# Shorter setup: first-batch statistics staged through idle work buffers, chirp arithmetic batched, column tables moved to ScalarE and GpSimd

A Trainium2 kernel in raw Bass, reviewed for correctness before it was run.

## The reference

~~~python
import numpy as np
import jax
import jax.numpy as jnp
def _softmax(x, axis=-1):
    return jax.nn.softmax(x, axis=axis)
def _gelu(x):
    return jax.nn.gelu(x, approximate=True)
def _silu(x):
    return jax.nn.silu(x)
def _sigmoid(x):
    return jax.nn.sigmoid(x)
def _layernorm(x, axis=-1, eps=1e-5):
    m = jnp.mean(x, axis=axis, keepdims=True)
    v = jnp.var(x, axis=axis, keepdims=True)
    return (x - m) / jnp.sqrt(v + eps)
def _scatter_add(tgt, idx, src, axis=0):
    return tgt.at[idx].add(src)
def _segment_sum(src, seg, n):
    return jax.ops.segment_sum(src, seg, n)
kernel_name = 'mk_conv_preact_d2_conv_nchw32_f63137'
def setup_inputs(seed: int = 0):
    np.random.seed(seed)
    _w = jnp.asarray
    def _rec_inputs():
        import jax
        import jax.numpy as jnp
        _gk = jax.random.key(seed)
        x = 7.22e-05 + 1 * jax.random.normal(jax.random.fold_in(_gk, 1), (4, 32, 256, 256), jnp.float32)
        return x
    x = _rec_inputs()
    def _L0_conv_setup():
        import jax, jax.numpy as jnp
        import numpy as np
        PI = np.pi
        EPS_A = 0.0001
        def _frft_1d(x, a):
            a = jnp.clip(a, EPS_A, 2.0 - EPS_A)
            N = x.shape[-1]
            x = jnp.fft.ifftshift(x, axes=-1)
            alpha = a * PI / 2.0
            tan_a2 = jnp.tan(a * PI / 4.0)
            sin_a = jnp.sin(alpha)
            n = jnp.arange(N, dtype=jnp.float32) - N // 2
            c1 = jnp.exp(-1j * PI * n ** 2 * tan_a2 / N)
            c2 = jnp.exp(-1j * PI * n ** 2 / (N * sin_a))
            y = jnp.fft.ifft(jnp.fft.fft(x * c1, axis=-1) * c2, axis=-1)
            y = y * c1 / jnp.sqrt(jnp.abs(sin_a) + 1e-12)
            return jnp.fft.fftshift(y, axes=-1)
        def _frft2d(x, ax, ay):
            y = _frft_1d(x, ay)
            y = jnp.swapaxes(_frft_1d(jnp.swapaxes(y, -1, -2), ax), -1, -2)
            return y
        key = jax.random.key(seed)
        kx, = jax.random.split(key, 1)
        B, C, H, W = (4, 32, 256, 256)
        x = jax.random.normal(kx, (B, C, H, W), dtype=jnp.float32)
        alpha = jnp.float32(0.5)
        w = jnp.zeros((C, 2 * C), dtype=jnp.float32)
        w = w.at[jnp.arange(C), jnp.arange(C)].set(1.0)
        return {'x': x, 'alpha': alpha, 'w': w}
    _L0_conv_all = _L0_conv_setup()
    _L0_conv_in = {k: v for k, v in _L0_conv_all.items() if k in ('alpha', 'w', )}
    del _L0_conv_all
    def _L1_conv_setup():
        import jax, jax.numpy as jnp
        import numpy as np
        key = jax.random.key(seed)
        k1, k2 = jax.random.split(key)
        x = jax.random.normal(k1, (8, 32, 252, 252), dtype=jnp.float32)
        weight = jax.random.normal(k2, (32, 32, 5, 5), dtype=jnp.float32)
        return {'x': x, 'weight': weight}
    _L1_conv_all = _L1_conv_setup()
    _L1_conv_in = {k: v for k, v in _L1_conv_all.items() if k in ('weight', )}
    del _L1_conv_all
    return {
        "x": x,
        "L0_conv_alpha": _L0_conv_in["alpha"],
        "L0_conv_w": _L0_conv_in["w"],
        "L1_conv_weight": _L1_conv_in["weight"],
    }
def reference(x, L0_conv_alpha, L0_conv_w, L1_conv_weight):
    import jax
    import jax.numpy as jnp
    def _L0_conv_ref(x, alpha, w):
        import jax, jax.numpy as jnp
        import numpy as np
        PI = np.pi
        EPS_A = 0.0001
        def _frft_1d(x, a):
            a = jnp.clip(a, EPS_A, 2.0 - EPS_A)
            N = x.shape[-1]
            x = jnp.fft.ifftshift(x, axes=-1)
            alpha = a * PI / 2.0
            tan_a2 = jnp.tan(a * PI / 4.0)
            sin_a = jnp.sin(alpha)
            n = jnp.arange(N, dtype=jnp.float32) - N // 2
            c1 = jnp.exp(-1j * PI * n ** 2 * tan_a2 / N)
            c2 = jnp.exp(-1j * PI * n ** 2 / (N * sin_a))
            y = jnp.fft.ifft(jnp.fft.fft(x * c1, axis=-1) * c2, axis=-1)
            y = y * c1 / jnp.sqrt(jnp.abs(sin_a) + 1e-12)
            return jnp.fft.fftshift(y, axes=-1)
        def _frft2d(x, ax, ay):
            y = _frft_1d(x, ay)
            y = jnp.swapaxes(_frft_1d(jnp.swapaxes(y, -1, -2), ax), -1, -2)
            return y
        Xc = x.astype(jnp.complex64)
        Y = _frft2d(Xc, alpha, alpha)
        out = jnp.concatenate([jnp.abs(Y), jnp.angle(Y) / PI], axis=1)
        out = jnp.einsum('oc,bchw->bohw', w, out)
        return out.astype(x.dtype)
    def _L1_conv_ref(x, weight):
        import jax, jax.numpy as jnp
        import numpy as np
        k = weight.shape[-1]
        p = k // 2
        xp = jnp.pad(x, ((0, 0), (0, 0), (p, p), (p, p)), mode='reflect')
        H, W = (xp.shape[-2], xp.shape[-1])
        wp = jnp.zeros((weight.shape[0], weight.shape[1], H, W), dtype=x.dtype)
        wp = wp.at[:, :, :k, :k].set(weight)
        shift = -k // 2
        wp = jnp.roll(wp, shift=(shift, shift), axis=(-2, -1))
        x_fft = jnp.fft.fft2(xp)
        w_fft = jnp.fft.fft2(wp)
        out_fft = jnp.einsum('bihw,oihw->bohw', x_fft, w_fft)
        out = jnp.fft.ifft2(out_fft).real
        return out[:, :, p:-p, p:-p]
    def _gn(v, G=16, eps=1e-5):
        B_, C_, H_, W_ = v.shape
        g = v.reshape(B_, G, C_ // G, H_, W_)
        m = jnp.mean(g, axis=(2, 3, 4), keepdims=True)
        s = jnp.var(g, axis=(2, 3, 4), keepdims=True)
        return ((g - m) / jnp.sqrt(s + eps)).reshape(v.shape)
    def _ln_c(v, eps=1e-6):
        m = jnp.mean(v, axis=1, keepdims=True)
        s = jnp.var(v, axis=1, keepdims=True)
        return (v - m) / jnp.sqrt(s + eps)
    def _ln_t(v, eps=1e-5):
        m = jnp.mean(v, axis=-1, keepdims=True)
        s = jnp.var(v, axis=-1, keepdims=True)
        return (v - m) / jnp.sqrt(s + eps)
    def _to_tokens(v):
        B_, C_, H_, W_ = v.shape
        return v.reshape(B_, C_, H_ * W_).transpose(0, 2, 1)
    def _from_tokens(t, like):
        B_, C_, H_, W_ = like.shape
        return t.transpose(0, 2, 1).reshape(B_, C_, H_, W_)
    x = x + _L0_conv_ref(_gn(x), L0_conv_alpha, L0_conv_w)
    x = x + _L1_conv_ref(_gn(x), L1_conv_weight)
    return x
_drawn_inputs = setup_inputs
def setup_inputs(seed=0):
    import zlib
    import numpy as np
    out = dict(_drawn_inputs(seed))
    spreads = {}
    factors = {}
    for name, (base, spread) in spreads.items():
        noise = np.random.default_rng([zlib.crc32(name.encode()), seed]).standard_normal(out[name].shape)
        drawn = base * np.exp(spread * noise) if base else spread * noise
        out[name] = jnp.asarray(drawn.astype(out[name].dtype))
    for name, factor in factors.items():
        out[name] = (out[name] * factor).astype(out[name].dtype)
    return out
~~~

## The kernel before

This version passed the check below.

Parts that the change does not touch are left out, as marked.

~~~python
from contextlib import ExitStack
import numpy as np
import concourse.bass as bass
from concourse import mybir
P = 128
F32 = mybir.dt.float32
F16 = mybir.dt.float16
I32 = mybir.dt.int32
ALU = mybir.AluOpType
ACT = mybir.ActivationFunctionType
AX_X = mybir.AxisListType.X
PI = float(np.float32(np.pi))
PI_LOW = float(np.pi - np.float64(np.float32(np.pi)))
HALF_PI = float(np.float32(np.pi / 2))
HALF_PI_LOW = float(np.pi / 2 - np.float64(np.float32(np.pi / 2)))
TWO_PI_A = 6.28125
TWO_PI_B = float(np.float32(2 * np.pi - TWO_PI_A))
TWO_PI_C = float(np.float32(2 * np.pi - TWO_PI_A - np.float64(np.float32(2 * np.pi - TWO_PI_A))))
ROUND = 12582912.0
X_SCALE = 64.0
G_SCALE = 4096.0
EPS = 1e-5
def frft_conv_kernel(nc, x, alpha, grid_sq, dft_cos, dft_sin, mix_w, conv_w, tap, quad_mean, out, x1_dram):
    B, C, H, W = x.shape
    Q = P // C
    NPAIR = C // 2
    NB = H // P
    EW, OW = W // 2 + 1, W // 2 - 1
    NBLK = H // Q + 1
    NUNIT = NBLK // 2 + 1
    HALF = NUNIT // 2
    ROWS = (HALF * 2 * Q, HALF * 2 * Q + Q)
    RMAX = ROWS[1]
    EXT = H + 4
    WP = W + 4
    KT = 5
    NOUT = H // Q // 2
    AHEAD = 3
    LINKS1 = 10
    LINKS2 = 14
    CB = 5
    assert P == Q * C and NB == 2 and NBLK == 65 and NUNIT == 33 and NOUT == 2 * HALF
    with ExitStack() as ctx:
        def sb(name, shape, dt=F32):
            return ctx.enter_context(nc.sbuf_tensor(name, shape, dt))
        psum = ctx.enter_context(nc.psum_tensor("psum", [P, 8, 512], F32))
        arena = sb("arena", [P, 8 * RMAX * C // 2])
        Zflat = arena[:, :].bitcast(F16).rearrange("p (l n) -> p l n", l=8)
        Z = arena[:, :].bitcast(F16).rearrange("p (t k r c) -> p t k r c", t=2, k=4, c=C)
# ... lines 50 to 80 left out
        outs = sb("outs", [P, 2, 2, W])
        ang_s = sb("ang_s", [P, 3, 3])
        sc = sb("sc", [P, 16])
        bst1 = sb("bst1", [P, C, 6])
        mv1 = sb("mv1", [P, NPAIR, 2])
        gn1 = sb("gn1", [P, 6, NPAIR])
        bst2 = sb("bst2", [P, NBLK, 6])
        gn2 = sb("gn2", [P, 16])
        wmax = sb("wmax", [P, 3])
        names = """consts_in setup_p setup_v setup_a setup_mm g_ready mid_in link raw_in0 raw_in1 norm_done raw_n raw_hi raw_lo
            s1_mm s1_free z_hi zmid_in s2_mm y_free odd_done sq_done sum_done r_done d_done rec_done u_done at_done
            sgn_done ang_done mix_mm x1_done st2_done res_in0 res_in1 res_in2 res_in3 x1_out0 x1_out1 x1_out2 x1_out3
            st_in0 st_in1 st1_done st1_v st1_p st1_a gn2_v gn2_p gn2_a w_in w_ready link1 link2
            xc_in xc_pad xc_n xc_hi xc_lo cv_mm cv_free cv_out0 cv_out1""".split()
        S = {n: ctx.enter_context(nc.semaphore(n)) for n in names}
        raw_in = [S["raw_in0"], S["raw_in1"]]
        res_in = [S[f"res_in{i}"] for i in range(4)]
        x1_out = [S[f"x1_out{i}"] for i in range(4)]
        st_in = [S["st_in0"], S["st_in1"]]
        cv_out = [S["cv_out0"], S["cv_out1"]]
        x_rows = x.rearrange("b c (k p) w -> b p c k w", p=P)
        x_stat = x.rearrange("b c (p r) w -> b p c (r w)", p=P)
        sums1 = psum[:, 5, 192:192 + 2 * NPAIR]
        sums1_sq = psum[:, 5, 224:224 + NPAIR]
        sums2 = psum[:, 5, 240:244]
        def rows_of(s, n):
            return psum[:, 2 * s:2 * s + 2, :].rearrange("p j (i r) -> p (j i) r", i=2)[:, :, 0:n]
        PRIME = {"raw_n": 2, "raw_lo": 2, "s1_free": 4, "y_free": 2, "cv_free": 2, "cv_out0": 64, "cv_out1": 64,
                 "st1_done": 2, "xc_lo": 1, "w_ready": 1, "x1_out0": 16, "x1_out1": 16, "x1_out2": 16, "x1_out3": 16}
        def wait(eng, name, n):
            eng.wait_ge(S[name], n + PRIME.get(name, 0))
        class Pair:
# ... lines 113 to 150 left out
            batch(0, False, True)
            with eng.Fori(1, B - 1) as b:
                batch(b, True, True)
            batch(B - 1, True, False)
            last_conv()
        def after(hf):
            if hf.h == 0:
                return Half(hf.b, 1, hf.conv, hf.stats)
            return Half(hf.b + 1, 0, True, True) if hf.stats else None
        block = ctx.enter_context(nc.Block())
        @block.sync
        def _(sp):
            sp.dma_start(grid[:, 0, :], grid_sq).then_inc(S["consts_in"], 16)
            sp.dma_start(sc[:, 0:1], alpha.to_broadcast([P, 1])).then_inc(S["consts_in"], 16)
            sp.dma_start(dft[:, 0, :, :], dft_cos.rearrange("(k p) m -> p k m", p=P)).then_inc(S["consts_in"], 16)
            sp.dma_start(dft[:, 1, :, :], dft_sin.rearrange("(k p) m -> p k m", p=P)).then_inc(S["consts_in"], 16)
            sp.dma_start(mixw[:, :, :], mix_w).then_inc(S["consts_in"], 16)
            sp.dma_start(tapm[:, :, :], tap).then_inc(S["consts_in"], 16)
            sp.dma_start(quadm[:, :], quad_mean).then_inc(S["consts_in"], 16)
            sp.dma_start(convw_raw[:, :, :, :], conv_w).then_inc(S["w_in"], 16)
            def load_stats(b, p):
                wait(sp, "st1_done", b * C + 2 * p)
                for k in range(2):
                    sp.dma_start(stat_in[:, k, :], x_stat[bass.ds(b, 1), :, bass.ds(2 * p + k, 1), :]
                                 .rearrange("b p c n -> (b p) (c n)")).then_inc(st_in[k], 16)
            def load_raw(hf, g, k, free=False):
                if not free:
                    wait(sp, "raw_n", hf.pairs + g - 1)
                sp.dma_start(raw[:, k, :, :, :], x_rows[bass.ds(hf.b, 1), :, bass.ds(2 * g, 2), :, :]
                             .rearrange("b p c k w -> (b p) c k w")).then_inc(raw_in[k], 16)
            with sp.Fori(0, NPAIR) as p:
                load_stats(0, p)
            sp.wait_ge(S["g_ready"], 2)
            sp.wait_ge(S["setup_p"], 1)
            for r, (t, im) in enumerate(((0, 0), (0, 0), (1, 0), (0, 1), (0, 1), (1, 1))):
                first = neg_mid[0:1, t, :] if im else Grow[0:1, t, 1, 0, 1:1 + EW]
                second = Grow[0:1, t, 1, 0 if im else 1, 1:1 + EW]
                sp.dma_start(Gmid[r:r + 1, 0:EW], first).then_inc(S["mid_in"], 16)
                sp.dma_start(Gmid[r:r + 1, EW:2 * EW], second).then_inc(S["mid_in"], 16)
            def load_res(hf, u, s):
                b, h = hf.b, hf.h
                per = 9 if s == 0 else 8
                wait(sp, f"x1_out{s}", b * (16 * per) + 64 * h + 4 * (u - s))
                for q in range(Q):
                    row = 8 * u + (q - 1 + 8 * HALF * h)
# ... lines 196 to 204 left out
            def load_chunk(cb, e):
                wait(sp, "xc_lo", cb * HALF + e)
                sp.dma_start(x1t[:, :, 1:1 + W], x1_dram[bass.ds(cb, 1), :, bass.ds(4 * e, CB), :]
                             .rearrange("b p j w -> (b p) j w")).then_inc(S["xc_in"], 16)
            def store_out(cb, p, k):
                wait(sp, "cv_free", cb * NOUT + p + 1)
                for q in range(Q):
                    sp.dma_start(out[bass.ds(cb, 1), :, bass.ds(8 * p + q, 2, step=4), :]
                                 .rearrange("b c r w -> (b c) r w"), outs[C * q:C * q + C, k, :, :])\
                      .then_inc(cv_out[k], 16)
            def start_conv(cb):
                for s in range(4):
                    wait(sp, f"x1_out{s}", (cb + 1) * (16 * (9 if s == 0 else 8)))
                load_chunk(cb, 0)
            def pre(hf):
# ... lines 220 to 224 left out
            def half(hf):
# ... lines 226 to 236 left out
                def step(u, s, pair):
# ... lines 238 to 244 left out
                    if hf.has(u - 3):
                        v, t, m = u - 3, (s + 1) % 4, hf.blocks(u - 3)
                        sp.wait_ge(S["x1_done"], hf.first + v + 1)
                        sp.dma_start(x1_dram[bass.ds(b, 1), :, bass.ds(2 * v + 2 * HALF * hf.h, m), :]
                                     .rearrange("b p j w -> (b p) j w"), res[:, t, 0:m, :]).then_inc(x1_out[t], 16)
# ... lines 250 to 254 left out
            def last():
# ... lines 256 to 262 left out
                for k in range(2):
                    wait(sp, f"cv_out{k}", B * HALF * 64)
            pre(Half(0, 0, False, True))
            for k in range(4):
                ahead(Half(0, 0, False, True), k)
            batches(sp, half, last)
        @block.gpsimd
        def _(pool):
            for name, n in PRIME.items():
                pool.sem_inc(S[name], n)
            nc.gpsimd.memset(Zmid[:, :], 0.0)
            nc.gpsimd.memset(Gmid[:, :], 0.0).then_inc(S["setup_p"], 1)
            def pair_lo(hf, g, k):
                pool.wait_ge(S["raw_hi"], hf.pairs + g + 1)
                nc.gpsimd.tensor_tensor(split[:, k, 1], fold[:, k % 2], split[:, k, 0], ALU.subtract)\
                    .then_inc(S["raw_lo"], 1)
            def ahead(hf, k):
                if hf and k < 2:
                    pair_lo(hf, k, k)
            def chunk_lo(cb, e, k):
                pool.wait_ge(S["xc_hi"], cb * HALF + e + 1)
                nc.gpsimd.tensor_tensor(conv_in[:, k, 1], x1t[:, :, :], conv_in[:, k, 0], ALU.subtract)\
                    .then_inc(S["xc_lo"], 1)
            def half(hf):
# ... lines 287 to 293 left out
                def step(u, s, pair):
                    if hf.has(u):
                        n = hf.blocks(u)
                        pool.wait_ge(S["sq_done"], hf.first + u + 1)
                        nc.gpsimd.tensor_tensor(sq[:, s % 2, 0, 0:n], sq[:, s % 2, 0, 0:n], sq[:, s % 2, 1, 0:n], ALU.add)\
                            .then_inc(S["sum_done"], 1)
                    if hf.has(u - 1):
                        v, t, m = u - 1, (s + 3) % 4, hf.blocks(u - 1)
                        pool.wait_ge(S["rec_done"], hf.first + v + 1)
                        nc.gpsimd.tensor_tensor(ang[:, t, 0:m], trf[:, t, 0:m, 0, :], sq[:, t % 2, 0, 0:m], ALU.mult)\
                            .then_inc(S["u_done"], 1)
                    if hf.has(u):
                        pool.wait_ge(S["r_done"], hf.first + u + 1)
                        nc.gpsimd.tensor_tensor(sq[:, s % 2, 0, 0:n], sq[:, s % 2, 1, 0:n], mag[:, s, 0:n], ALU.add)\
                            .then_inc(S["d_done"], 1)
# ... lines 309 to 319 left out
                ahead(Half(0, 0, False, True), k)
            batches(pool, half, last)
        @block.scalar
        def _(act):
            A = nc.scalar
            act.wait_ge(S["setup_v"], 1)
            A.activation(grid[:, 0, :], grid[:, 1, :], ACT.Sin).then_inc(S["setup_a"], 1)
            act.wait_ge(S["setup_v"], 2)
            A.activation(grid[:, 1, :], grid[:, 1, :], ACT.Sin).then_inc(S["setup_a"], 1)
            def root_of_variance1(b):
                act.wait_ge(S["st1_v"], b * 3 + 3)
                A.activation(gn1[:, 3, :], gn1[:, 1, :], ACT.Sqrt).then_inc(S["st1_a"], 1)
            def root_of_variance2(cb):
                act.wait_ge(S["gn2_v"], cb * 4 + 3)
                A.activation(gn2[:, 5:6], gn2[:, 4:5], ACT.Sqrt).then_inc(S["gn2_a"], 1)
            def pair_hi(hf, g, k):
                wait(act, "raw_n", hf.pairs + g + 1)
                A.copy(split[:, k, 0], fold[:, k % 2]).then_inc(S["raw_hi"], 1)
            def normalise(hf, g, k):
                act.wait_ge(S["link1"], (hf.b + 1) * LINKS1)
                act.wait_ge(raw_in[k], (hf.pairs + g) * 8 + (16 - 8 * k))
                for c in range(2):
                    A.activation(raw[:, k, c], raw[:, k, c], ACT.Identity, bias=gn1[:, 5, bass.ds(g, 1)],
                                 scale=gn1[:, 4, bass.ds(g, 1)]).then_inc(S["norm_done"], 1)
            def chunk_hi(cb, e, k):
                act.wait_ge(S["xc_n"], cb * HALF + e + 1)
                A.copy(conv_in[:, k, 0], x1t[:, :, :]).then_inc(S["xc_hi"], 1)
            def rows_out(cb, p, k, before):
                act.wait_ge(S["cv_mm"], cb * NOUT + p + 1)
                wait(act, f"cv_out{k}", cb * (HALF * 64) + before * 64)
                A.activation(outs[:, k, :, :], psum[:, 6 + k, :].rearrange("p (j w) -> p j w", j=2),
                             ACT.Identity, bias=gn2[:, 8:9], scale=gn2[:, 9:10]).then_inc(S["cv_free"], 1)
            def ahead(hf, k):
                if hf and k == 0:
# ... lines 354 to 360 left out
            def half(hf):
                def product_hi(c, s):
                    act.wait_ge(S["s1_mm"], hf.chans + c + 1)
                    A.activation(Z[:, 0, :, 0:hf.rows, bass.ds(c, 1)].rearrange("p k r c -> p k (r c)"),
                                 rows_of(s, hf.rows), ACT.Copy, scale=1.0 / G_SCALE).then_inc(S["z_hi"], 1)
                def pair(g, k):
                    for e in range(2):
# ... lines 368 to 386 left out
                def step(u, s, pair):
                    if hf.has(u):
                        n = hf.blocks(u)
                        act.wait_ge(S["s2_mm"], hf.first + u + 1)
                        k = 2 * (s % 2)
                        A.copy(odd[:, s % 2, 0:n, :], psum[:, k:k + n, 2 * EW:512])
                        A.copy(trf[:, s, 0:n, :, 0:EW:EW - 1], psum[:, k:k + n, 0:2 * EW]
                               .rearrange("p j (i w) -> p j i w", i=2)[:, :, :, 0:EW:EW - 1]).then_inc(S["odd_done"], 1)
                    if hf.has(u - 2):
                        v, t, m = u - 2, (s + 2) % 4, hf.blocks(u - 2)
                        act.wait_ge(S["u_done"], hf.first + v + 1)
                        A.activation(ang[:, t, 0:m], ang[:, t, 0:m], ACT.Arctan).then_inc(S["at_done"], 1)
                        A.activation(trf[:, t, 0:m, 1, :], trf[:, t, 0:m, 1, :], ACT.Sign).then_inc(S["sgn_done"], 1)
                    if hf.has(u):
                        wait(act, "y_free", hf.first + u + 1)
                        A.activation(sq[:, s % 2, 0, 0:n], trf[:, s, 0:n, 0, :], ACT.Square)
                        A.activation(sq[:, s % 2, 1, 0:n], trf[:, s, 0:n, 1, :], ACT.Square).then_inc(S["sq_done"], 1)
                        act.wait_ge(S["sum_done"], hf.first + u + 1)
                        A.activation(mag[:, s, 0:n], sq[:, s % 2, 0, 0:n], ACT.Sqrt, bias=tiny[:, 0:1])
                        A.activation(sq[:, s % 2, 1, 0:n], trf[:, s, 0:n, 1, :], ACT.Abs).then_inc(S["r_done"], 1)
                    e = hf.next_chunk(pair)
                    if e is not None:
# ... lines 409 to 429 left out
            batches(act, half, last)
        @block.vector
        def _(dve):
            V = nc.vector
            chain = [0]
            def link(ins):
                chain[0] += 1
                ins.then_inc(S["link"], 1)
                dve.wait_ge(S["link"], chain[0])
            V.memset(ones[:, :], 1.0 / P)
            V.memset(tiny[:, :], 2.0 ** -60)
            dve.wait_ge(S["consts_in"], 16 * 7)
            a = sc[:, 1:2]
            link(V.tensor_scalar(a, sc[:, 0:1], float(np.float32(1e-4)), float(np.float32(2.0 - 1e-4)), ALU.max, ALU.min))
            y, z, acc = ang_s[:, 0, :], ang_s[:, 1, :], ang_s[:, 2, :]
            link(V.tensor_scalar(sc[:, 2:3], a, PI, None, ALU.mult))
            link(V.tensor_scalar(y[:, 0:1], sc[:, 2:3], 0.5, None, ALU.mult))
            link(V.tensor_scalar(y[:, 1:2], sc[:, 2:3], 0.25, None, ALU.mult))
            link(V.tensor_scalar(y[:, 2:3], y[:, 1:2], -1.0, HALF_PI, ALU.mult, ALU.add))
# ... lines 449 to 476 left out
            for part in (TWO_PI_A, TWO_PI_B, TWO_PI_C):
                link(V.scalar_tensor_tensor(th, kk, -part, th, ALU.mult, ALU.add))
            V.tensor_scalar(kk, th, 3.1415925, -3.1415925, ALU.min, ALU.max).then_inc(S["setup_v"], 1)
            dve.wait_ge(S["setup_a"], 1)
            dve.wait_ge(S["setup_v"], 1)
            link(V.scalar_tensor_tensor(kk, kk, -1.0, kk, ALU.mult, ALU.max))
            V.tensor_scalar(kk, kk, -1.0, HALF_PI, ALU.mult, ALU.add).then_inc(S["setup_v"], 1)
            dve.wait_ge(S["setup_a"], 2)
            sin_, cos_ = th, kk
            link(V.tensor_scalar(sc[:, 10:12], sin_[:, 2:4], -1.0, None, ALU.mult))
            for t in range(2):
                for k in range(2):
                    V.tensor_scalar(kern[:, t, k, 0:256], dft[:, t, k, :], cos_[:, 2 + k:3 + k], None, ALU.mult)
                    ins = V.tensor_scalar(kern[:, t, k, 256:512], dft[:, t, k, :], sc[:, 10 + k:11 + k], None, ALU.mult)
            ins.then_inc(S["g_ready"], 1)
            link(V.tensor_scalar(sc[:, 12:14], cos_[:, 0:2], G_SCALE / W, None, ALU.mult))
            link(V.tensor_scalar(sc[:, 14:16], sin_[:, 0:2], G_SCALE / W, None, ALU.mult))
            dve.wait_ge(S["setup_mm"], 1)
            rc, rs = cos_[:, 4:260], sin_[:, 4:260]
            for j in range(3):
                cr, ci = psum[:, j, 0:256], psum[:, j, 256:512]
                cp, sp_ = sc[:, 12 + j // 2:13 + j // 2], sc[:, 14 + j // 2:15 + j // 2]
                t0, t1, ur, ui = (part_tmp[:, 4 * j + n, :] for n in range(4))
                link(V.tensor_scalar(t0, cr, cp, None, ALU.mult))
                link(V.scalar_tensor_tensor(ur, ci, sp_, t0, ALU.mult, ALU.add))
                link(V.tensor_scalar(t1, cr, sp_, None, ALU.mult))
                link(V.scalar_tensor_tensor(ui, ci, cp, t1, ALU.mult, ALU.subtract))
                gr, gi = parts[:, j, 0:256], parts[:, j, 256:512]
                link(V.tensor_tensor(t0, ur, rc, ALU.mult))
                link(V.tensor_tensor(t1, ui, rs, ALU.mult))
                link(V.tensor_tensor(gr, t0, t1, ALU.add))
                link(V.tensor_tensor(t0, ui, rc, ALU.mult))
                link(V.tensor_tensor(t1, ur, rs, ALU.mult))
                link(V.tensor_tensor(gi, t0, t1, ALU.subtract))
            link(V.tensor_tensor(g_sum, parts[:, 0, :], parts[:, 1, :], ALU.add))
            for j, full in ((0, g_sum), (1, parts[:, 2, :])):
                f = full.rearrange("p (i n) -> p i n", i=2)
                link(V.tensor_copy(Grow[:, 0, j, :, 1:1 + H], f))
                link(V.tensor_tensor(Grow[:, 1, j, :, 1:1 + H], f, Grow[:, 0, j, :, 1:1 + H], ALU.subtract))
            for to, of in ((0, 2), (H + 1, H - 1), (H + 2, H - 2), (H + 3, 3)):
                for t in range(2):
                    V.tensor_copy(Grow[:, t, :, :, to:to + 1], Grow[:, t, :, :, of:of + 1])
            for base, first, n, j in ((0, 0, EW, 0), (3 * EW, 1, OW, 1)):
                f = parts[:, j, :].rearrange("p (i n) -> p i n", i=2)[:, :, first:first + n]
                hi = Gcol[:, 0, base + n:base + 3 * n].rearrange("p (i n) -> p i n", i=2)
                lo = Gcol[:, 1, base + n:base + 3 * n].rearrange("p (i n) -> p i n", i=2)
                link(V.tensor_copy(hi, f))
                link(V.tensor_tensor(lo, f, hi, ALU.subtract))
                for t in range(2):
                    link(V.tensor_scalar(Gcol[:, t, base:base + n], Gcol[:, t, base + 2 * n:base + 3 * n], -1.0, None,
                                         ALU.mult))
            V.tensor_scalar(neg_mid[0:1, :, :], Grow[0:1, :, 1, 1, 1:1 + EW], -1.0, None, ALU.mult)\
                .then_inc(S["g_ready"], 1)
            def pair_stats(b, p):
                for k in range(2):
                    dve.wait_ge(st_in[k], b * (16 * NPAIR) + 16 * p + 16)
                    V.bn_stats(bst1[:, bass.ds(2 * p + k, 1), :].rearrange("p c s -> p (c s)"), stat_in[:, k, :])\
                        .then_inc(S["st1_done"], 1)
            def link1(ins, b, n):
                ins.then_inc(S["link1"], 1)
                dve.wait_ge(S["link1"], b * LINKS1 + n)
            mean, var, w0, w1 = (gn1[:, n, :] for n in range(4))
            def spread1(b):
                dve.wait_ge(S["st1_done"], (b + 1) * C + PRIME["st1_done"])
                V.memset(gn1[:, 2:4, :], 0.0)
                for g in range(NPAIR):
                    ins = V.bn_aggr(mv1[:, g, :], bst1[:, 2 * g:2 * g + 2, :].rearrange("p c s -> p (c s)"))
                ins.then_inc(S["st1_v"], 1)
            def mean1(b):
                dve.wait_ge(S["st1_p"], b * 2 + 1)
# ... lines 547 to 555 left out
                dve.wait_ge(S["st1_v"], b * 3 + 3)
                link1(V.reciprocal(w0, w1), b, 3)
                link1(V.tensor_tensor(w0, w0, var, ALU.mult), b, 4)
                link1(V.tensor_tensor(w0, w0, w1, ALU.add), b, 5)
                link1(V.tensor_scalar(w0, w0, 0.5, None, ALU.mult), b, 6)
                link1(V.reciprocal(w0, w0), b, 7)
                link1(V.tensor_scalar(gn1[:, 4, :], w0, X_SCALE, None, ALU.mult), b, 8)
                link1(V.tensor_tensor(w0, mean, gn1[:, 4, :], ALU.mult), b, 9)
                V.tensor_scalar(gn1[:, 5, :], w0, -1.0, None, ALU.mult).then_inc(S["link1"], 1)
            with dve.Fori(0, NPAIR) as p:
                pair_stats(0, p)
            spread1(0)
            mean1(0)
            scale1(0)
            def link2(ins, b, n):
                ins.then_inc(S["link2"], 1)
                dve.wait_ge(S["link2"], b * LINKS2 + n)
            def fold_pair(hf, g, k):
                wait(dve, "raw_lo", hf.pairs + g - 1)
                for c in range(2):
                    dve.wait_ge(S["norm_done"], 2 * hf.pairs + 2 * g + (c + 1))
                    a = raw[:, k, c]
                    V.tensor_tensor(fold[:, k, 0, c, :, 1:P], a[:, :, 1:P], a[:, :, W - 1:P:-1], ALU.add)
                    V.tensor_tensor(fold[:, k, 1, c, :, 1:P], a[:, :, 1:P], a[:, :, W - 1:P:-1], ALU.subtract)
                a = raw[:, k].rearrange("p c k w -> p (c k) w")
                e = fold[:, k].rearrange("p f c k w -> p f (c k) w")
                V.tensor_copy(e[:, :, :, 0].rearrange("p f n -> p n f"), a[:, :, 0:P + 1:P]).then_inc(S["raw_n"], 1)
            def ahead(hf, k):
                if hf and k in (0, 1, 3):
                    fold_pair(hf, k - k // 3, (0, 1, None, 0)[k])
            def normalise_x1(cb, e):
                dve.wait_ge(S["xc_in"], (cb * HALF + e + 1) * 16)
                V.tensor_scalar(x1t[:, :, 1:1 + W], x1t[:, :, 1:1 + W], gn2[:, 11:12], gn2[:, 12:13],
                                ALU.mult, ALU.add).then_inc(S["xc_pad"], 1)
                dve.wait_ge(S["xc_pad"], cb * HALF + e + 1)
                V.tensor_copy(x1t[:, :, 0:1], x1t[:, :, 2:3])
# ... lines 592 to 637 left out
            def half(hf):
# ... lines 639 to 665 left out
                def step(u, s, pair):
                    if hf.has(u):
                        n, k = hf.blocks(u), 2 * (s % 2)
                        dve.wait_ge(S["odd_done"], hf.first + u + 1)
                        ev = psum[:, k:k + n, 0:2 * EW].rearrange("p j (i w) -> p j i w", i=2)[:, :, :, 1:EW - 1]
                        od = odd[:, s % 2, 0:n, :].rearrange("p j (i w) -> p j i w", i=2)
                        V.tensor_tensor(trf[:, s, 0:n, :, 1:EW - 1], ev, od, ALU.add)
                        V.tensor_tensor(trf[:, s, 0:n, :, W - 1:EW - 1:-1], ev, od, ALU.subtract).then_inc(S["y_free"], 1)
                    if hf.has(u - 1):
                        v, t, m = u - 1, (s + 3) % 4, hf.blocks(u - 1)
                        d = sq[:, t % 2, 0, 0:m]
                        dve.wait_ge(S["d_done"], hf.first + v + 1)
                        V.reciprocal(d, d).then_inc(S["rec_done"], 1)
                    if hf.has(u - 2):
                        v, t, m = u - 2, (s + 2) % 4, hf.blocks(u - 2)
                        dve.wait_ge(S["sgn_done"], hf.first + v + 1)
                        V.scalar_tensor_tensor(ang[:, t, 0:m], ang[:, t, 0:m], float(np.pi / 4), trf[:, t, 0:m, 1, :],
                                               ALU.subtract, ALU.mult).then_inc(S["ang_done"], 1)
                    if hf.has(u - 3):
                        v, t, m = u - 3, (s + 1) % 4, hf.blocks(u - 3)
                        per = 9 if t == 0 else 8
                        dve.wait_ge(S["mix_mm"], hf.first + v + 1)
                        if isinstance(v, int):
                            dve.wait_ge(res_in[t], b * (64 * per) + 256 * hf.h + 64 * (v // 4 + 1))
                        else:
                            dve.wait_ge(res_in[t], b * (64 * per) + 256 * hf.h + 16 * v + (64 - 16 * t))
                        V.tensor_tensor(res[:, t, 0:m, :], psum[:, 4 + t % 2, 0:256 * m].rearrange("p (j w) -> p j w", j=m),
                                        res[:, t, 0:m, :], ALU.add).then_inc(S["x1_done"], 1)
                        dve.wait_ge(S["x1_done"], hf.first + v + 1)
                        for e in range(m):
                            V.bn_stats(bst2[:, bass.ds(2 * v + (e + 2 * HALF * hf.h), 1), :].rearrange("p c s -> p (c s)"),
# ... lines 697 to 704 left out
                        (spread1, mean1, scale1)[k](b + 1)
                walk(dve, step, hf.n, start, lambda k: ahead(after(hf), k))
            def last():
                for part in (spread2, mean2, var2, scale2, factor2):
                    part(B - 1)
                normalise_x1(B - 1, 0)
                weights(B - 1)
                with dve.Fori(1, HALF) as e:
                    normalise_x1(B - 1, e)
            dve.wait_ge(S["w_in"], 16)
            V.tensor_copy(middle[:, :, :], convw_raw[:, :, 3, :])
            link(V.tensor_reduce(wmax[:, 2:3], convw_raw[:, :, :, :], mybir.AxisListType.XYZ, ALU.min))
            link(V.tensor_reduce(wmax[:, 0:1], convw_raw[:, :, :, :], mybir.AxisListType.XYZ, ALU.max))
            link(V.scalar_tensor_tensor(wmax[:, 0:1], wmax[:, 2:3], -1.0, wmax[:, 0:1], ALU.mult, ALU.max))
            for k in range(4):
                ahead(Half(0, 0, False, True), k)
            batches(dve, half, last)
        @block.tensor
        def _(pe):
            T = nc.tensor
            pe.wait_ge(S["g_ready"], 1)
            for j, r, tables in ((0, 0, (0,)), (1, 0, (1,)), (2, 1, (0, 1))):
                terms = [(t, k) for t in tables for k in range(2)]
                for t, k in terms:
                    ins = T.matmul(psum[:, j, :], dft[:, t, k, P * r:P * r + P], kern[:, t, k, :],
                                   start=(t, k) == terms[0], stop=(t, k) == terms[-1])
            ins.then_inc(S["setup_mm"], 1)
            def sum1(b, n):
                pe.wait_ge(S["st1_v"], b * 3 + (n + 1))
                if n == 0:
                    T.matmul(sums1, ones[:, :], mv1[:, :, :].rearrange("p g s -> p (g s)"), start=True, stop=True)\
# ... lines 736 to 738 left out
            def sum2(cb, n):
                pe.wait_ge(S["gn2_v"], cb * 4 + (1, 2, 4)[n])
                to, by, of = ((sums2[:, 0:2], quadm, gn2[:, 0:2]), (sums2[:, 2:3], quadm, gn2[:, 7:8]),
                              (sums2[:, 3:4], ones, wmax[:, 1:2]))[n]
                T.matmul(to, by[:, :], of, start=True, stop=True).then_inc(S["gn2_p"], 1)
            def sum2_read(cb, n):
                name, value = (("link2", cb * LINKS2 + 2), ("gn2_v", cb * 4 + 3), ("link2", cb * LINKS2 + 12))[n]
                pe.wait_ge(S[name], value)
            def conv_pair(cb, p, chunk, k, j):
                wait(pe, "cv_free", cb * NOUT + p - 1)
                wait(pe, "w_ready", cb * 2 + 2)
                wait(pe, "xc_lo", cb * HALF + chunk + 1)
                n = 0
                for kb in range(2):
                    for kx in range(KT):
                        for xt, wt in ((0, 0), (1, 0), (0, 1)):
# ... lines 755 to 757 left out
                            n += 1
                ins.then_inc(S["cv_mm"], 1)
            def half(hf):
                b, R = hf.b, hf.rows
                first_row = ROWS[0] * hf.h
                def channel(c, k, e, sums=None):
                    s = (2 * k + e) % 4
                    wait(pe, "s1_free", hf.chans + c - 3)
                    first = not isinstance(hf.first, int) or hf.first > 0
                    if first and s == 0:
                        wait(pe, "y_free", hf.first)
                    if first and s == 2:
                        pe.wait_ge(S["x1_done"], hf.first)
                    if s == 3 and hf.conv:
                        wait(pe, "cv_free", (b - 1) * NOUT + HALF * hf.h)
                    if sums is not None:
                        sum2(b - 1, sums)
                    for f in range(2):
# ... lines 776 to 778 left out
                        for kb in range(NB):
                            for xt, gt in ((0, 0), (0, 1), (1, 0)):
# ... lines 781 to 783 left out
                                n += 1
                    ins.then_inc(S["s1_mm"], 1)
                pe.wait_ge(S["g_ready"], 2)
                def rows_pair(g, k, sums=None):
                    wait(pe, "raw_lo", hf.pairs + g + 1)
                    for e in range(2):
                        channel(2 * g + e, k, e, None if e else sums)
                turns = 2 if hf.h == 0 and hf.conv else 0
                for g in range(4 * turns):
                    rows_pair(g, g % 4, {3: 0, 5: 1, 7: 2}.get(g))
                with pe.Fori(turns, NPAIR // 4) as i:
                    for k in range(4):
                        rows_pair(4 * i + k, k)
                def transform(u, s, n):
                    if isinstance(u, int) and u == 0:
                        pe.wait_ge(S["mid_in"], 192)
                        pe.wait_ge(S["zmid_in"], (b * 2 + hf.h + 1) * 96)
                    wait(pe, "y_free", hf.first + u - 1)
                    for j in range(n):
                        cols = bass.ds((2 * u + j) * P, P)
                        for f, base, w, at in ((0, 0, EW, 0), (1, 3 * EW, OW, 2 * EW)):
                            dst = psum[:, 2 * (s % 2) + j, at:at + 2 * w]
                            m = 0
                            for ri in range(2):
                                for zt, gt in ((0, 0), (0, 1), (1, 0)):
# ... lines 809 to 812 left out
                            if f == 0:
                                ins = T.matmul(dst, Zmid[:, cols], Gmid[:, :], start=False, stop=True)
                    ins.then_inc(S["s2_mm"], 1)
                def mix(u, s, n):
                    pe.wait_ge(S["ang_done"], hf.first + u + 1)
                    dst = psum[:, 4 + s % 2, 0:256 * n]
                    T.matmul(dst, mixw[:, 0, :], mag[:, s, 0:n].rearrange("p j w -> p (j w)"), start=True, stop=False)
                    T.matmul(dst, mixw[:, 1, :], ang[:, s, 0:n].rearrange("p j w -> p (j w)"),
                             start=False, stop=True).then_inc(S["mix_mm"], 1)
                def step(u, s, pair):
                    if isinstance(u, int) and u == 0:
                        wait(pe, "s1_free", hf.chans + C)
                    if pair is not None and hf.conv:
                        conv_pair(b - 1, pair.p + HALF * hf.h, pair.c + HALF // 2 * hf.h, pair.k, pair.j)
# ... lines 827 to 834 left out
            def last():
                wait(pe, "cv_free", (B - 1) * NOUT)
                for n in range(3):
                    sum2(B - 1, n)
# ... lines 839 to 845 left out
def kernel(**inputs):
# ... lines 847 to 850 left out
    B, C, H, W = x.shape
    Q = P // C
    w0 = np.asarray(inputs["L0_conv_w"])
    w1 = np.asarray(inputs["L1_conv_weight"])
    KT = w1.shape[-1]
# ... lines 856 to 873 left out
    grid_sq = np.concatenate([pos.reshape(2, P).T, frq.reshape(2, P).T, np.tile(pos, (P, 1))], axis=1).astype(np.float32)
# ... lines 875 to 881 left out
    args = [nc.dram_tensor(k, a.shape, f32, kind="ExternalInput").ap() for k, a in arrays.items()]
    args.append(nc.dram_tensor("out", x.shape, f32, kind="ExternalOutput").ap())
    args.append(nc.dram_tensor("x1_dram", (B, P, H // Q + 1, W), f32, kind="Internal").ap())
# ... lines 885 to 888 left out
~~~

## The change

The change shortens the serial setup before the first transform. The first batch's statistics arrive as eight four-channel DMAs, double-buffered in the two halves of the idle `trf` buffer, and VectorE fits their `bn_stats` around its other setup work. The kernel-table arithmetic is regrouped so that one `link` covers a round of independent operations. The column tables `Gcol` are built by ScalarE (high halves and negated parts) and GpSimd (low halves), in parallel with VectorE's row tables, and TensorE waits for them on `gcol_ready`.

~~~diff
--- before.py
+++ after.py
@@ -86,9 +86,9 @@
         gn1 = sb("gn1", [P, 6, NPAIR])
         bst2 = sb("bst2", [P, NBLK, 6])
         gn2 = sb("gn2", [P, 16])
         wmax = sb("wmax", [P, 3])
-        names = """consts_in setup_p setup_v setup_a setup_mm g_ready mid_in link raw_in0 raw_in1 norm_done raw_n raw_hi raw_lo
+        names = """consts_in first_in0 first_in1 parts_done gcol_hi gcol_lo gcol_ready setup_p setup_v setup_a setup_mm g_ready mid_in link raw_in0 raw_in1 norm_done raw_n raw_hi raw_lo
             s1_mm s1_free z_hi zmid_in s2_mm y_free odd_done sq_done sum_done r_done d_done rec_done u_done at_done
             sgn_done ang_done mix_mm x1_done st2_done res_in0 res_in1 res_in2 res_in3 x1_out0 x1_out1 x1_out2 x1_out3
             st_in0 st_in1 st1_done st1_v st1_p st1_a gn2_v gn2_p gn2_a w_in w_ready link1 link2
             xc_in xc_pad xc_n xc_hi xc_lo cv_mm cv_free cv_out0 cv_out1""".split()
@@ -96,8 +96,9 @@
         raw_in = [S["raw_in0"], S["raw_in1"]]
         res_in = [S[f"res_in{i}"] for i in range(4)]
         x1_out = [S[f"x1_out{i}"] for i in range(4)]
         st_in = [S["st_in0"], S["st_in1"]]
+        first_in = [S["first_in0"], S["first_in1"]]
         cv_out = [S["cv_out0"], S["cv_out1"]]
         x_rows = x.rearrange("b c (k p) w -> b p c k w", p=P)
         x_stat = x.rearrange("b c (p r) w -> b p c (r w)", p=P)
         sums1 = psum[:, 5, 192:192 + 2 * NPAIR]
@@ -156,8 +157,18 @@
         def after(hf):
             if hf.h == 0:
                 return Half(hf.b, 1, hf.conv, hf.stats)
             return Half(hf.b + 1, 0, True, True) if hf.stats else None
+        GCOL = ((0, 0, EW), (3 * EW, 1, OW))
+        def gcol_part(j):
+            base, first, n = GCOL[j]
+            part = parts[:, j, :].rearrange("p (i n) -> p i n", i=2)[:, :, first:first + n]
+            return (part, *(Gcol[:, t, base + n:base + 3 * n].rearrange("p (i n) -> p i n", i=2) for t in range(2)))
+        def minus_im(j):
+            base, _, n = GCOL[j]
+            return [Gcol[:, t, base:base + n] for t in range(2)]
+        def four_channels(k):
+            return trf[:, 2 * k:2 * k + 2].rearrange("p s b i w -> p (s b) (i w)")
         block = ctx.enter_context(nc.Block())
         @block.sync
         def _(sp):
             sp.dma_start(grid[:, 0, :], grid_sq).then_inc(S["consts_in"], 16)
@@ -177,10 +188,12 @@
                 if not free:
                     wait(sp, "raw_n", hf.pairs + g - 1)
                 sp.dma_start(raw[:, k, :, :, :], x_rows[bass.ds(hf.b, 1), :, bass.ds(2 * g, 2), :, :]
                              .rearrange("b p c k w -> (b p) c k w")).then_inc(raw_in[k], 16)
-            with sp.Fori(0, NPAIR) as p:
-                load_stats(0, p)
+            for g in range(C // 4):
+                if g >= 2:
+                    wait(sp, "st1_done", 4 * (g - 1))
+                sp.dma_start(four_channels(g % 2), x_stat[0, :, 4 * g:4 * g + 4, :]).then_inc(first_in[g % 2], 16)
             sp.wait_ge(S["g_ready"], 2)
             sp.wait_ge(S["setup_p"], 1)
             for r, (t, im) in enumerate(((0, 0), (0, 0), (1, 0), (0, 1), (0, 1), (1, 1))):
                 first = neg_mid[0:1, t, :] if im else Grow[0:1, t, 1, 0, 1:1 + EW]
@@ -271,8 +284,13 @@
             for name, n in PRIME.items():
                 pool.sem_inc(S[name], n)
             nc.gpsimd.memset(Zmid[:, :], 0.0)
             nc.gpsimd.memset(Gmid[:, :], 0.0).then_inc(S["setup_p"], 1)
+            pool.wait_ge(S["gcol_hi"], 1)
+            for j in range(2):
+                part, hi, lo = gcol_part(j)
+                ins = nc.gpsimd.tensor_tensor(lo, part, hi, ALU.subtract)
+            ins.then_inc(S["gcol_lo"], 1)
             def pair_lo(hf, g, k):
                 pool.wait_ge(S["raw_hi"], hf.pairs + g + 1)
                 nc.gpsimd.tensor_tensor(split[:, k, 1], fold[:, k % 2], split[:, k, 0], ALU.subtract)\
                     .then_inc(S["raw_lo"], 1)
@@ -325,8 +343,19 @@
             act.wait_ge(S["setup_v"], 1)
             A.activation(grid[:, 0, :], grid[:, 1, :], ACT.Sin).then_inc(S["setup_a"], 1)
             act.wait_ge(S["setup_v"], 2)
             A.activation(grid[:, 1, :], grid[:, 1, :], ACT.Sin).then_inc(S["setup_a"], 1)
+            act.wait_ge(S["parts_done"], 1)
+            for j in range(2):
+                part, hi, lo = gcol_part(j)
+                ins = A.copy(hi, part)
+            ins.then_inc(S["gcol_hi"], 1)
+            act.wait_ge(S["gcol_lo"], 1)
+            for j in range(2):
+                _, hi, lo = gcol_part(j)
+                for im, to in zip((hi[:, 1, :], lo[:, 1, :]), minus_im(j)):
+                    ins = A.activation(to, im, ACT.Copy, scale=-1.0)
+            ins.then_inc(S["gcol_ready"], 1)
             def root_of_variance1(b):
                 act.wait_ge(S["st1_v"], b * 3 + 3)
                 A.activation(gn1[:, 3, :], gn1[:, 1, :], ACT.Sqrt).then_inc(S["st1_a"], 1)
             def root_of_variance2(cb):
@@ -435,8 +464,13 @@
             def link(ins):
                 chain[0] += 1
                 ins.then_inc(S["link"], 1)
                 dve.wait_ge(S["link"], chain[0])
+            def first_stats(groups):
+                for g in groups:
+                    dve.wait_ge(first_in[g % 2], 16 * (g // 2) + 16)
+                    for c in range(4):
+                        V.bn_stats(bst1[:, 4 * g + c, :], four_channels(g % 2)[:, c, :]).then_inc(S["st1_done"], 1)
             V.memset(ones[:, :], 1.0 / P)
             V.memset(tiny[:, :], 2.0 ** -60)
             dve.wait_ge(S["consts_in"], 16 * 7)
             a = sc[:, 1:2]
@@ -490,47 +524,55 @@
                     ins = V.tensor_scalar(kern[:, t, k, 256:512], dft[:, t, k, :], sc[:, 10 + k:11 + k], None, ALU.mult)
             ins.then_inc(S["g_ready"], 1)
             link(V.tensor_scalar(sc[:, 12:14], cos_[:, 0:2], G_SCALE / W, None, ALU.mult))
             link(V.tensor_scalar(sc[:, 14:16], sin_[:, 0:2], G_SCALE / W, None, ALU.mult))
+            first_stats(range(0, 3))
+            dve.wait_ge(S["w_in"], 16)
+            V.tensor_copy(middle[:, :, :], convw_raw[:, :, 3, :])
+            V.tensor_reduce(wmax[:, 2:3], convw_raw[:, :, :, :], mybir.AxisListType.XYZ, ALU.min)
+            link(V.tensor_reduce(wmax[:, 0:1], convw_raw[:, :, :, :], mybir.AxisListType.XYZ, ALU.max))
+            V.scalar_tensor_tensor(wmax[:, 0:1], wmax[:, 2:3], -1.0, wmax[:, 0:1], ALU.mult, ALU.max)
             dve.wait_ge(S["setup_mm"], 1)
             rc, rs = cos_[:, 4:260], sin_[:, 4:260]
-            for j in range(3):
-                cr, ci = psum[:, j, 0:256], psum[:, j, 256:512]
-                cp, sp_ = sc[:, 12 + j // 2:13 + j // 2], sc[:, 14 + j // 2:15 + j // 2]
-                t0, t1, ur, ui = (part_tmp[:, 4 * j + n, :] for n in range(4))
-                link(V.tensor_scalar(t0, cr, cp, None, ALU.mult))
-                link(V.scalar_tensor_tensor(ur, ci, sp_, t0, ALU.mult, ALU.add))
-                link(V.tensor_scalar(t1, cr, sp_, None, ALU.mult))
-                link(V.scalar_tensor_tensor(ui, ci, cp, t1, ALU.mult, ALU.subtract))
-                gr, gi = parts[:, j, 0:256], parts[:, j, 256:512]
-                link(V.tensor_tensor(t0, ur, rc, ALU.mult))
-                link(V.tensor_tensor(t1, ui, rs, ALU.mult))
-                link(V.tensor_tensor(gr, t0, t1, ALU.add))
-                link(V.tensor_tensor(t0, ui, rc, ALU.mult))
-                link(V.tensor_tensor(t1, ur, rs, ALU.mult))
-                link(V.tensor_tensor(gi, t0, t1, ALU.subtract))
+            work = [[part_tmp[:, 4 * j + n, :] for n in range(4)] + [parts[:, j, 0:256], parts[:, j, 256:512]]
+                    for j in range(3)]
+            for j, (t0, t1, ur, ui, gr, gi) in enumerate(work):
+                V.tensor_scalar(t0, psum[:, j, 0:256], sc[:, 12 + j // 2:13 + j // 2], None, ALU.mult)
+                ins = V.tensor_scalar(t1, psum[:, j, 0:256], sc[:, 14 + j // 2:15 + j // 2], None, ALU.mult)
+            link(ins)
+            for j, (t0, t1, ur, ui, gr, gi) in enumerate(work):
+                V.scalar_tensor_tensor(ur, psum[:, j, 256:512], sc[:, 14 + j // 2:15 + j // 2], t0, ALU.mult, ALU.add)
+                ins = V.scalar_tensor_tensor(ui, psum[:, j, 256:512], sc[:, 12 + j // 2:13 + j // 2], t1,
+                                             ALU.mult, ALU.subtract)
+            link(ins)
+            for t0, t1, ur, ui, gr, gi in work:
+                V.tensor_tensor(gr, ur, rc, ALU.mult)
+                V.tensor_tensor(t1, ui, rs, ALU.mult)
+                V.tensor_tensor(gi, ui, rc, ALU.mult)
+                ins = V.tensor_tensor(t0, ur, rs, ALU.mult)
+            link(ins)
+            for t0, t1, ur, ui, gr, gi in work:
+                V.tensor_tensor(gr, gr, t1, ALU.add)
+                ins = V.tensor_tensor(gi, gi, t0, ALU.subtract)
+            ins.then_inc(S["parts_done"], 1)
+            dve.wait_ge(S["parts_done"], 1)
             link(V.tensor_tensor(g_sum, parts[:, 0, :], parts[:, 1, :], ALU.add))
-            for j, full in ((0, g_sum), (1, parts[:, 2, :])):
-                f = full.rearrange("p (i n) -> p i n", i=2)
-                link(V.tensor_copy(Grow[:, 0, j, :, 1:1 + H], f))
-                link(V.tensor_tensor(Grow[:, 1, j, :, 1:1 + H], f, Grow[:, 0, j, :, 1:1 + H], ALU.subtract))
+            rows = [full.rearrange("p (i n) -> p i n", i=2) for full in (g_sum, parts[:, 2, :])]
+            for j in range(2):
+                ins = V.tensor_copy(Grow[:, 0, j, :, 1:1 + H], rows[j])
+            link(ins)
+            for j in range(2):
+                ins = V.tensor_tensor(Grow[:, 1, j, :, 1:1 + H], rows[j], Grow[:, 0, j, :, 1:1 + H], ALU.subtract)
+            link(ins)
             for to, of in ((0, 2), (H + 1, H - 1), (H + 2, H - 2), (H + 3, 3)):
                 for t in range(2):
                     V.tensor_copy(Grow[:, t, :, :, to:to + 1], Grow[:, t, :, :, of:of + 1])
-            for base, first, n, j in ((0, 0, EW, 0), (3 * EW, 1, OW, 1)):
-                f = parts[:, j, :].rearrange("p (i n) -> p i n", i=2)[:, :, first:first + n]
-                hi = Gcol[:, 0, base + n:base + 3 * n].rearrange("p (i n) -> p i n", i=2)
-                lo = Gcol[:, 1, base + n:base + 3 * n].rearrange("p (i n) -> p i n", i=2)
-                link(V.tensor_copy(hi, f))
-                link(V.tensor_tensor(lo, f, hi, ALU.subtract))
-                for t in range(2):
-                    link(V.tensor_scalar(Gcol[:, t, base:base + n], Gcol[:, t, base + 2 * n:base + 3 * n], -1.0, None,
-                                         ALU.mult))
             V.tensor_scalar(neg_mid[0:1, :, :], Grow[0:1, :, 1, 1, 1:1 + EW], -1.0, None, ALU.mult)\
                 .then_inc(S["g_ready"], 1)
+            first_stats(range(3, C // 4))
             def pair_stats(b, p):
                 for k in range(2):
-                    dve.wait_ge(st_in[k], b * (16 * NPAIR) + 16 * p + 16)
+                    dve.wait_ge(st_in[k], (b - 1) * (16 * NPAIR) + 16 * p + 16)
                     V.bn_stats(bst1[:, bass.ds(2 * p + k, 1), :].rearrange("p c s -> p (c s)"), stat_in[:, k, :])\
                         .then_inc(S["st1_done"], 1)
             def link1(ins, b, n):
                 ins.then_inc(S["link1"], 1)
@@ -561,10 +603,8 @@
                 link1(V.reciprocal(w0, w0), b, 7)
                 link1(V.tensor_scalar(gn1[:, 4, :], w0, X_SCALE, None, ALU.mult), b, 8)
                 link1(V.tensor_tensor(w0, mean, gn1[:, 4, :], ALU.mult), b, 9)
                 V.tensor_scalar(gn1[:, 5, :], w0, -1.0, None, ALU.mult).then_inc(S["link1"], 1)
-            with dve.Fori(0, NPAIR) as p:
-                pair_stats(0, p)
             spread1(0)
             mean1(0)
             scale1(0)
             def link2(ins, b, n):
@@ -710,13 +750,8 @@
                 normalise_x1(B - 1, 0)
                 weights(B - 1)
                 with dve.Fori(1, HALF) as e:
                     normalise_x1(B - 1, e)
-            dve.wait_ge(S["w_in"], 16)
-            V.tensor_copy(middle[:, :, :], convw_raw[:, :, 3, :])
-            link(V.tensor_reduce(wmax[:, 2:3], convw_raw[:, :, :, :], mybir.AxisListType.XYZ, ALU.min))
-            link(V.tensor_reduce(wmax[:, 0:1], convw_raw[:, :, :, :], mybir.AxisListType.XYZ, ALU.max))
-            link(V.scalar_tensor_tensor(wmax[:, 0:1], wmax[:, 2:3], -1.0, wmax[:, 0:1], ALU.mult, ALU.max))
             for k in range(4):
                 ahead(Half(0, 0, False, True), k)
             batches(dve, half, last)
         @block.tensor
@@ -795,8 +830,9 @@
                     for k in range(4):
                         rows_pair(4 * i + k, k)
                 def transform(u, s, n):
                     if isinstance(u, int) and u == 0:
+                        pe.wait_ge(S["gcol_ready"], 1)
                         pe.wait_ge(S["mid_in"], 192)
                         pe.wait_ge(S["zmid_in"], (b * 2 + hf.h + 1) * 96)
                     wait(pe, "y_free", hf.first + u - 1)
                     for j in range(n):
~~~

## The check

The check is the build for the chip, then a run in the instruction-level simulator with its race detector on. The run must end, and the outputs must be finite and agree with the reference within bounds. The ways it can end:

A. it passes
B. a data race: two accesses to the same memory (SBUF, PSUM or DRAM) that nothing orders, a PSUM bank conflict among them
C. a semaphore race: a wait that different increments can meet, or an increment or clear that is not ordered with a wait and can change what the wait sees
D. deadlock or hang: instructions wait on each other for ever, whether the build finds the cycle, the simulator stops, or the run times out
E. NaN or inf turns up in an output or on the way
F. wrong values: finite, but they differ from the reference by more than the check allows
G. a read of memory that was never written or still holds another tile's data, or an access out of bounds
H. the build refuses the kernel: no space, an operand or instruction that the hardware rules do not allow, or a check of the builder such as low-precision accumulation
I. the chip stops the program with an error

## The review, before the run

**Chirp arithmetic.** Round one writes `t0`, `t1`; round two `ur`, `ui`; round three the products; round four combines them. Each round ends in `link(ins)` or the `parts_done` wait, and VectorE finishes in order. `t0` and `t1` are overwritten only after their readers are linked. The formulas are unchanged: `gr = ur*rc + ui*rs`, `gi = ui*rc - ur*rs`. Safe.

**Gcol.** ScalarE waits `parts_done`, writes both `hi` and raises `gcol_hi`. GpSimd writes both `lo` and raises `gcol_lo`. ScalarE waits for that before negating, which also orders its own earlier `hi` writes. TensorE waits `gcol_ready` before the first transform. `hi[:, 1, :]` covers `base+2n : base+3n`, the old source. Safe.

`g_ready` = 2 no longer implies that `parts` has been read. Its allocation is not shown. If it lies in `arena`, ScalarE's first `Z` write follows its own `gcol_lo` wait, so that is ordered. An overlap with `raw` would race.

**Staging in trf.** A half holds `[P, 4, 512]`, matching `x_stat[0, :, 4 * g:4 * g + 4, :]`. The first real `trf` write follows `s2_mm`, which depends on normalisation. That depends on `spread1(0)`, which waits for `C + 2` = 34 on `st1_done`: all 32 statistics plus the prime. Safe.

**Counts.** Eight groups of four give the same 32 increments as before. Each `first_in` semaphore has one DMA in flight and reaches 16, 32, 48, 64, matching `16 * (g // 2) + 16`. `st_in` now starts with batch 1, and `pair_stats` uses `(b - 1)`. Six new semaphores bring the total to 69.

**Deadlock.** Load 2 needs group 0, and VectorE reaches that without SP's later work. Loads 3 and 4 need groups 1 and 2, inside `range(0, 3)`. Loads 5 to 7 need groups 3 to 5, which VectorE reaches after raising `g_ready`. The ScalarE/GpSimd exchange has no cycle.

**wmax and middle.** The second reduction's `link` covers the first. The unlinked `scalar_tensor_tensor` is covered by later links.

**Least trusted: `st1_done`, which has two sources.** GpSimd primes it by 2 through `pool.sem_inc(S[name], n)`; VectorE adds 1 per `bn_stats`. Previously SP waited for the prime (`wait(sp, "st1_done", b * C + 2 * p)`, at least 2) before its first load. Every VectorE increment was therefore causally after the prime.

Now `if g >= 2:` sends loads 0 and 1 without any wait. VectorE can make eight increments from those two groups. Before them it waits only on `consts_in`, `setup_a`, `setup_v`, its own links and `first_in`; none of these descends from GpSimd. The prime is concurrent with all eight.

At g = 2 SP waits for `4*(2-1) + 2 = 6`. Prime 2 plus VectorE's first four increments meets it. So does VectorE's first six with no prime. The increments for channels 4 and 5 need neither SP's wait nor the prime, so the wait has two possible sets of causes. At g = 3 the threshold 10 can likewise be met by 2 + 8, or by ten VectorE increments if the prime is late.

The data stays safe either way: at least four VectorE increments are needed, so slot 0 has been read. In the expected timing GpSimd also primes very early. A detector that requires a wait's increments to be determined by ordering would still reject this. The other visible primed semaphores keep the discipline: their first consumer waits for the prime, or for one issued later by GpSimd, before the other engine increments.

No numerical or dtype change is large enough to matter. The low-half subtraction on GpSimd mirrors `pair_lo`.

Chances: A 0.36, B 0.07, C 0.47, D 0.03, E 0.01, F 0.02, G 0.02, H 0.01, I 0.01.

Forecast: C

## The result

The version failed with a semaphore race.

~~~text
SemaphoreRace: SP (I-63) waits for semaphore $149 st1_done >= 6, which can be met by Pool (I-3534) (incremented it to 2), DVE (I-7491) (incremented it to 3), DVE (I-7492) (incremented it to 4), DVE (I-7493) (incremented it to 5), DVE (I-7494) (incremented it to 6) and also by DVE (I-7491) (incremented it to 3), DVE (I-7492) (incremented it to 4), DVE (I-7493) (incremented it to 5), DVE (I-7494) (incremented it to 6), DVE (I-7496) (incremented it to 7), DVE (I-7497) (incremented it to 8), DVE (I-7498) (incremented it to 9), DVE (I-7499) (incremented it to 10): on hardware the wait may pass after either.
~~~

## The repair

A later version passed the same check. Against the failing version:

~~~diff
--- before.py
+++ after.py
@@ -81,19 +81,19 @@
         outs = sb("outs", [P, 2, 2, W])
         ang_s = sb("ang_s", [P, 3, 3])
         sc = sb("sc", [P, 16])
         bst1 = sb("bst1", [P, C, 6])
         mv1 = sb("mv1", [P, NPAIR, 2])
         gn1 = sb("gn1", [P, 6, NPAIR])
         bst2 = sb("bst2", [P, NBLK, 6])
         gn2 = sb("gn2", [P, 16])
         wmax = sb("wmax", [P, 3])
-        names = """consts_in first_in0 first_in1 parts_done gcol_hi gcol_lo gcol_ready setup_p setup_v setup_a setup_mm g_ready mid_in link raw_in0 raw_in1 norm_done raw_n raw_hi raw_lo
+        names = """primed consts_in first_in0 first_in1 parts_done gcol_hi gcol_lo gcol_ready setup_p setup_v setup_a setup_mm g_ready mid_in link raw_in0 raw_in1 norm_done raw_n raw_hi raw_lo
             s1_mm s1_free z_hi zmid_in s2_mm y_free odd_done sq_done sum_done r_done d_done rec_done u_done at_done
             sgn_done ang_done mix_mm x1_done st2_done res_in0 res_in1 res_in2 res_in3 x1_out0 x1_out1 x1_out2 x1_out3
             st_in0 st_in1 st1_done st1_v st1_p st1_a gn2_v gn2_p gn2_a w_in w_ready link1 link2
             xc_in xc_pad xc_n xc_hi xc_lo cv_mm cv_free cv_out0 cv_out1""".split()
         S = {n: ctx.enter_context(nc.semaphore(n)) for n in names}
         raw_in = [S["raw_in0"], S["raw_in1"]]
         res_in = [S[f"res_in{i}"] for i in range(4)]
         x1_out = [S[f"x1_out{i}"] for i in range(4)]
         st_in = [S["st_in0"], S["st_in1"]]
@@ -183,18 +183,19 @@
                 wait(sp, "st1_done", b * C + 2 * p)
                 for k in range(2):
                     sp.dma_start(stat_in[:, k, :], x_stat[bass.ds(b, 1), :, bass.ds(2 * p + k, 1), :]
                                  .rearrange("b p c n -> (b p) (c n)")).then_inc(st_in[k], 16)
             def load_raw(hf, g, k, free=False):
                 if not free:
                     wait(sp, "raw_n", hf.pairs + g - 1)
                 sp.dma_start(raw[:, k, :, :, :], x_rows[bass.ds(hf.b, 1), :, bass.ds(2 * g, 2), :, :]
                              .rearrange("b p c k w -> (b p) c k w")).then_inc(raw_in[k], 16)
+            sp.wait_ge(S["primed"], 1)
             for g in range(C // 4):
                 if g >= 2:
                     wait(sp, "st1_done", 4 * (g - 1))
                 sp.dma_start(four_channels(g % 2), x_stat[0, :, 4 * g:4 * g + 4, :]).then_inc(first_in[g % 2], 16)
             sp.wait_ge(S["g_ready"], 2)
             sp.wait_ge(S["setup_p"], 1)
             for r, (t, im) in enumerate(((0, 0), (0, 0), (1, 0), (0, 1), (0, 1), (1, 1))):
                 first = neg_mid[0:1, t, :] if im else Grow[0:1, t, 1, 0, 1:1 + EW]
                 second = Grow[0:1, t, 1, 0 if im else 1, 1:1 + EW]
@@ -277,18 +278,19 @@
                     wait(sp, f"cv_out{k}", B * HALF * 64)
             pre(Half(0, 0, False, True))
             for k in range(4):
                 ahead(Half(0, 0, False, True), k)
             batches(sp, half, last)
         @block.gpsimd
         def _(pool):
             for name, n in PRIME.items():
                 pool.sem_inc(S[name], n)
+            pool.sem_inc(S["primed"], 1)
             nc.gpsimd.memset(Zmid[:, :], 0.0)
             nc.gpsimd.memset(Gmid[:, :], 0.0).then_inc(S["setup_p"], 1)
             pool.wait_ge(S["gcol_hi"], 1)
             for j in range(2):
                 part, hi, lo = gcol_part(j)
                 ins = nc.gpsimd.tensor_tensor(lo, part, hi, ALU.subtract)
             ins.then_inc(S["gcol_lo"], 1)
             def pair_lo(hf, g, k):
                 pool.wait_ge(S["raw_hi"], hf.pairs + g + 1)
~~~

## Which parts matter

Each of these was run through the same check:

- only the part of the repair at lines 90 to 90 (from `names = """consts_in first_in0 first_in1 parts_done gcol_hi gcol_lo gc`) of the failing version: failed with a semaphore race, as before
- the repair without its part at lines 192 to 192 (from `for g in range(C // 4):`) of the failing version: failed with a semaphore race, as before
- the repair without its part at lines 286 to 286 (from `nc.gpsimd.memset(Zmid[:, :], 0.0)`) of the failing version: deadlocked ("DeadlockException: Deadlock detected! / simulate(): machine quiescent with 38 timeline(s) still parked — deadlock: /   core 0 I-11037: parked on DeviceAcquire { device: Engine { engine: PE, component: WAIT_STAGE }, role: OTHER, parts: DeviceParts { mask: 65535, mode: 0 } }")

## Why

**The fault.** `st1_done` is raised by two engines. GpSimd primes it by 2 through `pool.sem_inc(S[name], n)`, and VectorE adds 1 per `bn_stats`. The new first-batch loop on SP counts on that prime but lets VectorE start without it.

Before the change, SP's first statistics load ran `wait(sp, "st1_done", b * C + 2 * p)`. At b = 0 and p = 0 that is a wait for 0 + 2 = 2. Only the prime could meet it, because VectorE's `bn_stats` needed `st_in`, which that load raises. Every VectorE increment therefore came after the prime.

The change replaces this with `if g >= 2:` before `wait(sp, "st1_done", 4 * (g - 1))`. Loads 0 and 1 now leave with no wait, so VectorE can take both groups and make eight increments. Its earlier waits are on `consts_in`, `setup_a`, `setup_v`, its own links and `first_in`. In the printed lines none of these descends from GpSimd.

**The message.** The threshold 6 is the wait at g = 2: 4 × (2 − 1) + 2 = 6.
- The first set is the prime (to 2) and four VectorE increments (3 to 6).
- The second set is the eight VectorE increments alone. The values in brackets (3 to 10) are those of the run, where the prime had come first. Without it the eight count to 8, which also reaches 6.
- There are exactly eight because group 2's load stands after this wait. The list skips I-7495 after the first four, which fits the `first_in` wait between the two groups.

So the wait does not tell which increments have happened, and the race detector rejects it.

**The repair.** GpSimd issues `pool.sem_inc(S["primed"], 1)` after the loop over `PRIME`, and SP runs `sp.wait_ge(S["primed"], 1)` before the first load. `first_in` descends from those loads, so every first-batch `bn_stats` increment now follows the prime. At g = 2 the only way to 6 is the prime plus four VectorE increments. This restores the missing order; it does not merely hide it from the check.

The runs of parts show that both lines are needed.
- With only the new name in `names`, the race stays.
- Without the SP wait, the race stays, so the extra increment alone orders nothing.
- Without the GpSimd increment, the run deadlocks. SP's wait on `primed` stands before all its statistics loads, and no line raises `primed`. VectorE then waits for `first_in` from loads that SP never issues. The quoted line shows one of 38 parked timelines, held at PE's wait stage, and names no semaphore.

The name only declares the semaphore. The chirp regrouping, the `Gcol` split and the moved `wmax` work are untouched by the repair and passed with it.

**Not settled.** The message reports one wait. Whether the g = 3 wait (threshold 10) would be reported by itself was not run. A smaller repair is to have SP wait for 2 on `st1_done` before load 0, as the earlier code did; this was not run.

## On a chip

By the code's arithmetic this wait would do no harm on a chip. A late prime only makes it stricter: at g = 2 it needs four VectorE increments with the prime and six without, and group 0 has been read after four. The prime still arrives and `spread1(0)` waits for 34, which takes all 32 statistics and the prime, so here only the checker objects; no chip run is shown.

## The review in hindsight

The review forecast C and named the cause. The deciding step was to ask what the removed wait had done besides protecting a buffer: "Previously SP waited for the prime". It then saw that `if g >= 2:` "sends loads 0 and 1 without any wait", listed VectorE's earlier waits, and found none that descends from GpSimd.

The arithmetic for g = 2 matches the tool's two sets: 2 + 4, or VectorE's increments alone. The review named six of these and the tool lists all eight available; both reach the threshold.

It also kept the harmless data order apart from the ambiguous wait. The statement that the other visible primed semaphores "keep the discipline" was given without working any of them out. The repair orders SP behind all the primes at once, so no run tests that statement separately. A pass was still given 0.36 although the argument for the race was complete as far as the printed lines go.

## What to carry to other kernels

When one engine primes a semaphore and another increments it, make sure the second engine's first increment is ordered after the prime. A change that drops the first waits of a loop because the buffers start empty may also drop the only wait that saw the prime. For each wait, list every increment that can have happened by then, a DMA's +16 as sixteen separate ones, and check that, given the order they must come in, one set of them reaches the threshold and is part of every set that does. A separate semaphore raised after the priming orders nothing until an engine waits for it; it helps when the second engine, or something its first increment depends on, waits for it before that increment.
